# A change to a kernel

A Trainium2 kernel in raw Bass. Each change is traced through the code before it is run; then its result is given, and at the end why.

## The inputs

From the reference program:

~~~python
kernel_name = 'mk_conv_preact_d2_conv_nhwc64_f3f681'
_drawn_inputs = setup_inputs
def setup_inputs(seed: int = 0):
    np.random.seed(seed)
    _w = jnp.asarray
    def _rec_inputs():
        import jax
        import jax.numpy as jnp
        _gk = jax.random.key(seed)
        x = -0.000125 + 0.9999 * jax.random.normal(jax.random.fold_in(_gk, 1), (8, 256, 256, 64), jnp.float32)
        return x
    x = _rec_inputs()
    def _L0_conv_setup():
        import jax, jax.numpy as jnp
        import numpy as np
        N, R, C_IN, C_OUT, MODES = (8, 256, 64, 64, 16)
        key = jax.random.key(seed)
        k1, k2, k3, k4, k5 = jax.random.split(key, 5)
        std = 1.0 / (C_IN * C_OUT) * np.sqrt(2.0)
        return {'X': jax.random.normal(k1, (N, R, R, C_IN), dtype=jnp.float32), 'W_res': jax.random.normal(k2, (C_IN, C_OUT), dtype=jnp.float32) / np.sqrt(C_IN), 'b_res': jax.random.normal(k3, (C_OUT,), dtype=jnp.float32) * 0.01, 'fw0': jax.random.normal(k4, (C_IN, C_OUT, MODES, MODES, 2), dtype=jnp.float32) * std, 'fw1': jax.random.normal(k5, (C_IN, C_OUT, MODES, MODES, 2), dtype=jnp.float32) * std}
    _L0_conv_all = _L0_conv_setup()
    _L0_conv_in = {k: v for k, v in _L0_conv_all.items() if k in ('W_res', 'b_res', 'fw0', 'fw1', )}
    del _L0_conv_all
    def _L1_conv_setup():
        import jax, jax.numpy as jnp
        import numpy as np
        M0F, M0B, M1 = (16, 16, 17)
        key = jax.random.key(seed)
        k1, k2, k3 = jax.random.split(key, 3)
        X = jax.random.normal(k1, (16, 128, 128, 64), dtype=jnp.float32)
        kernel_re = jax.random.uniform(k2, (32, 17, 64, 64), dtype=jnp.float32)
        kernel_im = jax.random.uniform(k3, (32, 17, 64, 64), dtype=jnp.float32)
        return {'X': X, 'kernel_re': kernel_re, 'kernel_im': kernel_im}
    _L1_conv_all = _L1_conv_setup()
    _L1_conv_in = {k: v for k, v in _L1_conv_all.items() if k in ('kernel_re', 'kernel_im', )}
    del _L1_conv_all
    return {
        "x": x,
        "L0_conv_W_res": _L0_conv_in["W_res"],
        "L0_conv_b_res": _L0_conv_in["b_res"],
        "L0_conv_fw0": _L0_conv_in["fw0"],
        "L0_conv_fw1": _L0_conv_in["fw1"],
        "L1_conv_kernel_re": _L1_conv_in["kernel_re"],
        "L1_conv_kernel_im": _L1_conv_in["kernel_im"],
    }
def setup_inputs(seed=0):
    import zlib
    import numpy as np
    out = dict(_drawn_inputs(seed))
    spreads = {}
    factors = {'L0_conv_b_res': 8.0, 'L0_conv_fw0': 64.0, 'L0_conv_fw1': 64.0}
    for name, (base, spread) in spreads.items():
        noise = np.random.default_rng([zlib.crc32(name.encode()), seed]).standard_normal(out[name].shape)
        drawn = base * np.exp(spread * noise) if base else spread * noise
        out[name] = jnp.asarray(drawn.astype(out[name].dtype))
    for name, factor in factors.items():
        out[name] = (out[name] * factor).astype(out[name].dtype)
    return out
~~~

## The kernel

This version passes the check below. Parts that the changes do not touch are left out, as marked.

~~~python
from contextlib import ExitStack
import numpy as np
import concourse.bass as bass
from concourse import mybir
F32 = mybir.dt.float32
F32R = mybir.dt.float32r
ALU = mybir.AluOpType
ACT = mybir.ActivationFunctionType
AX = mybir.AxisListType
P = 128
B, H, W, C = 8, 256, 256, 64
J = W // P
JC = J * C
HALF = H // P
KX = 32
RI = 2
PIX = H * W
EPS = 1e-5
ROWS = 16
CHUNKS = H // ROWS
UNIT = CHUNKS // HALF
NCH = B * CHUNKS
BROWS = 4
BANKS = ROWS // BROWS
NB = BROWS * JC
SLOTS = 4
GC = 4
# ... lines 28 to 31 left out
        self.NG = groups
# ... lines 33 to 39 left out
        self.RR = C // (groups * GC)
# ... lines 41 to 43 left out
def tables():
# ... lines 45 to 53 left out
    for n, lay in enumerate((L0, L1)):
# ... lines 55 to 58 left out
        m = np.tile(np.where(ky == 0, 1.0, 2.0), 2) / PIX
# ... lines 60 to 68 left out
class Tiles:
    def __init__(self, nc, tag):
        self.nc, self.tag, self.stack = nc, tag, ExitStack()
    def __enter__(self):
        return self
    def __exit__(self, *a):
        return self.stack.__exit__(*a)
    def sb(self, name, shape, dt=F32):
        return self.stack.enter_context(self.nc.sbuf_tensor(f"{self.tag}_{name}", shape, dt))
    def ps(self, name, shape):
        return self.stack.enter_context(self.nc.psum_tensor(f"{self.tag}_{name}", shape, F32))
    def sem(self, name):
        return self.stack.enter_context(self.nc.semaphore(f"{self.tag}_{name}"))
    def sems(self, name, n):
        return [self.sem(f"{name}{i}") for i in range(n)]
def settle(eng, sem):
    eng.sem_inc(sem, 1)
def load_rows(eng, dst, src, sem):
    for h in range(0, ROWS, ROWS // 2):
        eng.dma_start(dst[:, h:h + ROWS // 2], src[:, h:h + ROWS // 2]).then_inc(sem, 16)
LOADED = 32
# ... lines 90 to 99 left out
            def _(sp):
                for dst, src in pairs:
                    sp.dma_start(dst[:], src).then_inc(loaded, 16)
                sp.wait_ge(hi_done, 1)
                for j in range(J):
                    sp.dma_start(k["wdiag"][j * C:(j + 1) * C, j * C:(j + 1) * C], d["W_res"]).then_inc(loaded, 16)
                sp.dma_start(k["wres"][:], d["W_res"]).then_inc(loaded, 16)
                sp.dma_start(k["bias"][:], d["b_res"].rearrange("(a c) -> a c", a=1).broadcast_to([B, C])).then_inc(loaded, 16)
                sp.wait_ge(loaded, 16 * (len(pairs) + J + 2))
            @block.vector
            def _(dve):
                nc.vector.memset(k["wdiag"][:], 0.0).then_inc(hi_done, 1)
                dve.wait_ge(loaded, 16 * (len(pairs) + J + 2))
                nc.vector.tensor_copy(hi0[:], raw[0][:]).then_inc(hi_done, 1)
                nc.vector.tensor_copy(k["inv_w1h"][:], raw[1][:]).then_inc(hi_done, 1)
                dve.wait_ge(hi_done, 3)
                nc.vector.tensor_copy(k["inv_w0"][0:C], raw[0][0:C]).then_inc(split, 1)
                nc.vector.tensor_tensor(k["inv_w0"][C:P], raw[0][C:P], hi0[C:P].bitcast(F32), ALU.subtract).then_inc(split, 1)
                nc.vector.tensor_tensor(k["inv_w1l"][:], raw[1][:], k["inv_w1h"][:].bitcast(F32), ALU.subtract).then_inc(split, 1)
def forward_w0(nc, lay, k, x_dram, t_dram, sq, fw_dram, fw_loaded):
    with Tiles(nc, "a") as t:
        x = t.sb("x", [P, SLOTS, ROWS, JC])
        q = t.sb("q", [P, 2, ROWS, JC])
        part = t.sb("part", [P, UNIT, C])
# ... lines 124 to 127 left out
        summed, copied, squared, reduced, final, tick = (t.sem(n) for n in names)
        PAIRS = SLOTS // 2
        N = NCH // SLOTS
        with nc.Block() as block:
            @block.sync
            def _(sp):
                with sp.Fori(0, N) as i:
                    for s in range(SLOTS):
                        if s % 2 == 0:
                            sp.wait_ge(summed, PAIRS * i + s // 2 + 1)
                            settle(sp, tick)
                            sp.wait_ge(squared, SLOTS * i + s + 2)
                        load_rows(sp, x[:, s], x_dram[SLOTS * i + s], loaded[s])
            @block.gpsimd
            def _(pool):
                with pool.Fori(0, N) as i:
                    for r in range(PAIRS):
                        pool.wait_ge(copied, PAIRS * i + r + 1 + 2)
                        for g in range(4):
                            pool.dma_start(t_dram[4 * (PAIRS * i + r) + g], ts[32 * g:32 * g + lay.KYR, r].rearrange("p (h c) -> p h c", c=C)).then_inc(stored[r], 16)
                for r in range(PAIRS):
                    pool.wait_ge(stored[r], 64 * N)
            @block.tensor
            def _(pe):
                pe.sem_inc(summed, PAIRS)
                with pe.Fori(0, N) as i:
                    for r in range(PAIRS):
                        for s in (2 * r, 2 * r + 1):
                            pe.wait_ge(loaded[s], LOADED * (i + 1))
                        pe.wait_ge(copied, PAIRS * i + r + 1)
                        for j in range(J):
                            for g in range(4):
                                s, h = 2 * r + g // 2, 8 * (g % 2)
                                mm = nc.tensor.matmul(tp[32 * g:32 * g + lay.KYR, r], k["fwd_w0"][:, j * lay.KYR:(j + 1) * lay.KYR],
                                                      x[:, s, h:h + 8, j * C:(j + 1) * C], start=(j == 0), stop=(j == J - 1))
                        mm.then_inc(summed, 1)
            @block.scalar
            def _(act):
                act.sem_inc(copied, PAIRS)
                act.sem_inc(squared, SLOTS)
                for half in range(2):
                    for o in range(0, C, C // 4):
                        cols = slice(o * L0.M, (o + C // 4) * L0.M)
                        act.dma_start(k["fw"][half * C:(half + 1) * C, cols], fw_dram[half][:, cols]).then_inc(fw_loaded, 16)
                with act.Fori(0, N) as i:
                    for s in range(SLOTS):
                        act.wait_ge(loaded[s], LOADED * (i + 1))
                        act.wait_ge(reduced, SLOTS * i + s + 1)
                        nc.scalar.activation(q[:, s % 2], x[:, s], ACT.Square).then_inc(squared, 1)
                        if s % 2:
                            r = s // 2
                            act.wait_ge(summed, PAIRS * i + r + 1 + PAIRS)
                            act.wait_ge(stored[r], 64 * i)
                            nc.scalar.activation(ts[:, r], tp[:, r], ACT.Copy).then_inc(copied, 1)
            @block.vector
            def _(dve):
                dve.sem_inc(reduced, 2)
                with dve.Fori(0, B * HALF) as u:
                    for s in range(UNIT):
                        dve.wait_ge(squared, UNIT * u + s + 1 + SLOTS)
                        if s == 0:
                            dve.wait_ge(final, u)
                        nc.vector.tensor_reduce(part[:, s], q[:, s % 2].rearrange("p h (j c) -> p c h j", j=J),
                                                AX.XY, ALU.add).then_inc(reduced, 1)
                    dve.wait_ge(reduced, UNIT * (u + 1) + 2)
                    nc.vector.tensor_reduce(sq[:, u], part[:].rearrange("p n c -> p c n"), AX.X, ALU.add).then_inc(final, 1)
def forward_h(nc, lay, tag, k, t_dram, xh_dram):
    with Tiles(nc, tag) as t:
        u = t.sb("u", [P, 2, HALF, lay.KYR * C])
        xs = t.sb("xs", [2 * KX, 2, lay.KY * C])
        NP = len(lay.pieces)
# ... lines 199 to 201 left out
        with nc.Block() as block:
            @block.sync
            def _(sp):
                with sp.Fori(0, B // 2) as i:
                    for s in range(2):
                        sp.wait_ge(summed, 2 * i + s + 1)
                        for half in range(HALF):
                            sp.dma_start(u[:, s, half], t_dram[HALF * (2 * i + s) + half]).then_inc(loaded[s], 16)
            @block.tensor
            def _(pe):
                pe.sem_inc(summed, 2)
                with pe.Fori(0, B // 2) as i:
                    for s in range(2):
                        pe.wait_ge(loaded[s], 16 * HALF * (i + 1))
                        pe.wait_ge(copied, 2 * i + s + 1)
                        for n, (a, e) in enumerate(lay.pieces):
                            for half in range(HALF):
                                for cs in range(2):
                                    tab = k["fwd_h"][:, (half * 2 + cs) * 2 * KX:(half * 2 + cs + 1) * 2 * KX]
                                    mm = nc.tensor.matmul(ps[0:2 * KX, s, n, 0:(e - a) * C], tab,
                                                          u[:, s, half, (cs * lay.KY + a) * C:(cs * lay.KY + e) * C],
                                                          start=(half == 0 and cs == 0), stop=(half == HALF - 1 and cs == 1))
                        mm.then_inc(summed, 1)
            @block.scalar
            def _(act):
                act.sem_inc(copied, 2)
                with act.Fori(0, B // 2) as i:
                    for s in range(2):
                        act.wait_ge(summed, 2 * i + s + 1 + 2)
                        act.wait_ge(stored[s], 16 * 4 * i)
                        for n, (a, e) in enumerate(lay.pieces):
                            last = nc.scalar.activation(xs[:, s, a * C:e * C], ps[0:2 * KX, s, n, 0:(e - a) * C], ACT.Copy)
                        last.then_inc(copied, 1)
            @block.gpsimd
            def _(pool):
                with pool.Fori(0, B // 2) as i:
                    for s in range(2):
                        pool.wait_ge(copied, 2 * i + s + 1 + 2)
                        for half in range(2):
                            for ri in range(RI):
                                row = ri * KX + half * KX // 2
                                pool.dma_start(xh_dram[half][ri][2 * i + s], xs[row:row + KX // 2, s]).then_inc(stored[s], 16)
                for s in range(2):
                    pool.wait_ge(stored[s], 16 * 4 * (B // 2))
def mix_modes(nc, lay, tag, k, sq, xh_dram, y_dram, weights):
    M, NQ, R, RM = lay.M, lay.NQ, lay.R, lay.RM
    Q2 = 2
    NT = NQ // Q2
    LOOP = (R - 1) // 2
    YS = 4
    with Tiles(nc, tag) as t:
# ... lines 253 to 259 left out
        py = t.ps("py", [P, 2, 512])
        names = ("xl", "statistic_mm", "statistic", "turned", "scaled", "dc", "staged", "mixed", "copied", "zeroed", "ready", "tick")
        S = {n: t.sem(n) for n in names}
# ... lines 263 to 265 left out
        with nc.Block() as block:
            @block.sync
            def _(sp):
                for half in range(2):
                    sp.dma_start(xl[:, :, half], xh_dram[half]).then_inc(S["xl"], 16)
                wt.sync(sp)
            @block.gpsimd
            def _(pool):
                def store(r, z, n):
                    pool.wait_ge(S["ready"], r + 1)
                    for half in range(2):
                        for g in range(4):
                            pool.dma_start(y_dram[half * 4 + g][r], ys[32 * g:32 * g + RI * B, z, half]).then_inc(stored[z], 16)
                with pool.Fori(0, R // YS) as i:
                    for z in range(YS):
                        store(YS * i + z, z, i)
                for r in range(R // YS * YS, R):
                    store(r, r % YS, r // YS)
                for z in range(YS):
                    pool.wait_ge(stored[z], 16 * 8 * len(range(z, R, YS)))
            @block.tensor
            def _(pe):
                pe.sem_inc(S["mixed"], 1)
                pe.wait_ge(S["xl"], 32)
                def turn(q):
                    return nc.tensor.transpose(pt[:, (q // Q2) % 2, (q % Q2) * P:(q % Q2 + 1) * P],
                                               xl[:, q].rearrange("p a c -> p (a c)"), k["ident"][:])
                def mix_round(r, z):
                    wt.tensor(pe, r, z)
                    pe.wait_ge(S["staged"], r + 1)
                    pe.wait_ge(S["copied"], r)
                    settle(pe, S["tick"])
                    for m in range(RM):
                        for part in range(2):
                            for g in range(4):
                                for half in range(2):
                                    rows = slice(half * C, half * C + C)
                                    out = py[32 * g:32 * g + RI * B, half, (z * RM + m) * C:(z * RM + m + 1) * C]
                                    lhs = xr[rows, z, g, m, 1 - part:3 - part]
                                    mm = nc.tensor.matmul(out, lhs, wt.rhs(half, g, m, part, z), start=(part == 0),
                                                          stop=(part == 1), skip_group_check=True)
                    mm.then_inc(S["mixed"], 1)
                pe.wait_ge(S["zeroed"], 1)
                for b in range(B):
                    for half in range(HALF):
                        nc.tensor.matmul(py[0:C, 0, b:b + 1], sq[:, HALF * b + half], k["ones"][:, 0:1], start=(half == 0),
                                         stop=(half == HALF - 1), skip_group_check=True)
                for q in range(Q2):
                    turn(q).then_inc(S["turned"], 1)
                pe.wait_ge(S["statistic"], 2)
                nc.tensor.matmul(py[:, 1, 0:2 * B], k["pairs"][:], st[0:C, DC:SSQ + 1], start=True, stop=True,
                                 skip_group_check=True).then_inc(S["statistic_mm"], 1)
                if lay is L0:
                    pe.wait_ge(S["statistic"], 9)
                    nc.tensor.matmul(py[0:B, 1, 128:128 + C], st[0:C, SHIFT], k["wres"][:], start=True, stop=True,
                                     skip_group_check=True).then_inc(S["statistic_mm"], 1)
                for n in range(1, NT):
                    if n >= 2:
                        pe.wait_ge(S["scaled"], n - 1)
                    for q in range(Q2 * n, Q2 * n + Q2):
                        turn(q).then_inc(S["turned"], 1)
                wt.tensor_start(pe)
                with pe.Fori(0, LOOP) as i:
                    for z in range(2):
                        wt.tensor_next(pe, 2 * i + z + 1, 1 - z, i + z)
                        mix_round(2 * i + z, z)
                for r in range(2 * LOOP, R):
                    if r + 1 < R:
                        wt.tensor_next(pe, r + 1, (r + 1) % 2, (r + 1) // 2)
                    mix_round(r, r % 2)
            @block.scalar
            def _(act):
                act.wait_ge(S["statistic"], 6)
                nc.scalar.activation(st[:, SD], st[:, VAR], ACT.Sqrt).then_inc(S["statistic"], 1)
                wt.scalar(act)
            @block.vector
            def _(dve):
                nc.vector.memset(py[:], 0.0).then_inc(S["zeroed"], 1)
                dve.wait_ge(S["turned"], Q2)
                first = pt[:, 0, 0:P].rearrange("p (r b m) -> p r b m", r=RI, b=B)
                nc.vector.tensor_copy(st[0:C, DC], first[0:C, 0, :, 0]).then_inc(S["statistic"], 1)
                nc.vector.tensor_copy(st[0:C, SSQ], py[0:C, 0, 0:B]).then_inc(S["statistic"], 1)
                dve.wait_ge(S["statistic_mm"], 1)
                n = 1.0 / (2 * PIX)
                nc.vector.tensor_scalar(st[:, MEAN], py[:, 1, 0:B], n, None, ALU.mult).then_inc(S["statistic"], 1)
                nc.vector.tensor_scalar(st[:, EX2], py[:, 1, B:2 * B], n, EPS, ALU.mult, ALU.add).then_inc(S["statistic"], 1)
                dve.wait_ge(S["statistic"], 4)
                nc.vector.tensor_tensor(st[:, MSQ], st[:, MEAN], st[:, MEAN], ALU.mult).then_inc(S["statistic"], 1)
# ... lines 354 to 363 left out
                for n in range(NT):
                    dve.wait_ge(S["turned"], Q2 * (n + 1))
                    for q in range(Q2):
                        for ri in range(RI):
                            src = pt[:, n % 2, q * P:(q + 1) * P].rearrange("p (r b m) -> p r m b", r=RI, b=B)[:, ri]
                            last = nc.vector.tensor_tensor(by_q[:, Q2 * n + q, ri], src, scale, ALU.mult)
                    last.then_inc(S["scaled"], 1)
                dve.wait_ge(S["scaled"], NT)
                dve.wait_ge(S["statistic"], 10)
# ... lines 373 to 383 left out
                def stage(r, z):
                    for m in range(RM):
                        nc.vector.tensor_copy(xr[:, z, :, m, 1:3].rearrange("p g s b -> p g (s b)"), by_round[:, r, :, m])
                        last = nc.vector.tensor_scalar(xr[:, z, :, m, 0], by_round[:, r, :, m, B:2 * B], -1.0, None, ALU.mult)
                    last.then_inc(S["staged"], 1)
                def copy_out(r, z, y, n):
                    dve.wait_ge(S["mixed"], r + 2)
# ... lines 391 to 401 left out
                def round_(r, z, y, n):
                    if not (isinstance(r, int) and r + 1 >= R):
                        dve.wait_ge(S["mixed"], r + 1)
                        stage(r + 1, 1 - z)
                    copy_out(r, z, y, n)
# ... lines 407 to 409 left out
                FULL = (R - 1) // YS
# ... lines 411 to 413 left out
                for r in range(YS * FULL, R):
                    round_(r, r % 2, r % YS, r // YS)
def each_round(eng, lay, body):
    with eng.Fori(0, lay.R // 2) as i:
        for z in range(2):
            body(2 * i + z, z)
    if lay.R % 2:
        body(lay.R - 1, 0)
class weights0:
    def __init__(self, nc, lay, t, k, S):
        self.nc, self.lay, self.k, self.S = nc, lay, k, S
        self.w = t.sb("w", [P, 2, 4 * lay.RM, RI * C])
        self.packed = t.sem("w_packed")
    def sync(self, sp):
        pass
    def tensor_start(self, pe):
        pass
    def tensor_next(self, pe, r, z, n):
        pass
    def tensor(self, pe, r, z):
        pe.wait_ge(self.packed, r + 1)
    def scalar(self, act):
        lay = self.lay
        act.wait_ge(self.k["fw_loaded"], 16 * 8)
        by_round = self.k["fw"][:].rearrange("p (o g r x) -> p r g x o", o=C, g=4, r=lay.R)
        def body(r, z):
            act.wait_ge(self.S["mixed"], r)
            dst = self.w[:, z].rearrange("p (g m) (i o) -> p g (m i) o", g=4, i=RI)
            self.nc.scalar.activation(dst, by_round[:, r], ACT.Copy).then_inc(self.packed, 1)
        each_round(act, lay, body)
    def rhs(self, half, g, m, part, z):
        return self.w[half * C:half * C + C, z, g * self.lay.RM + m, part * C:part * C + C]
class weights1:
    def __init__(self, nc, lay, t, k, S):
        self.nc, self.lay, self.k, self.S = nc, lay, k, S
        self.raw = t.sb("raw", [P, 2, 4 * lay.RM, 2, C])
        self.w = t.sb("w", [P, 2, 4 * lay.RM, P])
        self.ps = t.ps("pw", [P, 4, 512])
        self.loaded = t.sems("w_loaded", 2)
        self.turned, self.copied = t.sem("w_turned"), t.sem("w_copied")
    def sync(self, sp):
        def body(r, z):
            sp.wait_ge(self.turned, 4 * r)
            for ri in range(RI):
                for half in range(2):
                    for g in range(4):
                        sp.dma_start(self.raw[ri * C:(ri + 1) * C, z, 4 * g:4 * g + 4, half],
                                     self.k["kernel"][ri][half * 4 + g][r]).then_inc(self.loaded[z], 16)
        each_round(sp, self.lay, body)
    def tensor_start(self, pe):
        pe.sem_inc(self.turned, 4)
        self.tensor_next(pe, 0, 0, 0)
    def tensor_next(self, pe, r, z, n):
        pe.wait_ge(self.loaded[z], 256 * (n + 1))
        for b in range(4):
            pe.wait_ge(self.copied, 4 * r + b + 1)
            for q in range(4 * b, 4 * b + 4):
                mm = self.nc.tensor.transpose(self.ps[:, b, (q % 4) * P:(q % 4 + 1) * P], self.raw[:, z, q].rearrange("p a c -> p (a c)"), self.k["ident"][:])
            mm.then_inc(self.turned, 1)
    def tensor(self, pe, r, z):
        pe.wait_ge(self.copied, 4 * r + 8)
    def scalar(self, act):
        act.sem_inc(self.copied, 4)
        def body(r, z):
            act.wait_ge(self.S["mixed"], r)
            for b in range(4):
                act.wait_ge(self.turned, 4 * r + b + 5)
                self.nc.scalar.activation(self.w[:, z, 4 * b:4 * b + 4].rearrange("p q c -> p (q c)"), self.ps[:, b],
                                          ACT.Copy).then_inc(self.copied, 1)
        each_round(act, self.lay, body)
    def rhs(self, half, g, m, part, z):
        return self.w[half * C:half * C + C, z, g * self.lay.RM + m, part * C:part * C + C]
class InverseH:
    def __init__(self, nc, lay, t, k, y_dram):
        self.nc, self.lay, self.k, self.y_dram = nc, lay, k, y_dram
        self.gap = lay.LO > lay.KYR
        self.y = t.sb("y", [RI * KX, 2, lay.KY, C])
        self.g = t.sb("g", [P, 2, P, C], F32R)
        self.tab = t.sb("tab", [RI * KX, P])
        self.ps = t.ps("pg", [P, 512])
        self.loaded, self.ready = t.sem("y_loaded"), t.sem("y_ready")
        self.summed, self.hi, self.lo, self.zeroed = (t.sem("g_" + n) for n in ("summed", "hi", "lo", "zeroed"))
        self.doubled = t.sems("g_doubled", 2)
        self.tick, self.tick_sp = t.sem("g_tick"), t.sem("g_tick_sp")
    def load(self, sp, b, v):
        sp.wait_ge(self.summed, self.lay.RR * v + 1)
        settle(sp, self.tick_sp)
        sp.wait_ge(self.ready, 2 * v + 1)
        for cs in range(2):
            for ri in range(RI):
                src = self.y_dram[ri if cs == 0 else 1 - ri][b]
                sp.dma_start(self.y[ri * KX:(ri + 1) * KX, cs].rearrange("p k c -> p (k c)"), src).then_inc(self.loaded, 16)
    def start_tensor(self, pe):
        pe.sem_inc(self.summed, 1)
    def start_vector(self, dve):
        dve.sem_inc(self.lo, 1)
        dve.sem_inc(self.ready, 1)
        if self.gap:
            self.nc.vector.memset(self.g[:].bitcast(F32), 0.0).then_inc(self.zeroed, 1)
    def prepare(self, dve, v, half):
        dve.wait_ge(self.summed, self.lay.RR * v + 1)
        self.nc.vector.tensor_copy(self.tab[:], self.k["inv_h"][:, half * P:(half + 1) * P] if isinstance(half, int)
                                   else self.k["inv_h"][:].rearrange("p (a h) -> p a h", a=HALF)[:, half]).then_inc(self.ready, 1)
        dve.wait_ge(self.loaded, 64 * (v + 1))
        self.nc.vector.tensor_scalar(self.y[0:KX, 1], self.y[0:KX, 1], -1.0, None, ALU.mult).then_inc(self.ready, 1)
    def tensor(self, pe, r, v):
        lay = self.lay
        pe.wait_ge(self.ready, 2 * v + 3)
        pe.wait_ge(self.lo, lay.NG * (lay.RR * v + r) + 1)
        settle(pe, self.tick)
        for cc in range(GC):
            for g in range(lay.NG):
                c = (g * lay.RR + r) * GC + cc
                mm = self.nc.tensor.matmul(self.ps[lay.GP * g:lay.GP * g + lay.KYR, cc * P:(cc + 1) * P],
                                           self.y[:, :, :, c].rearrange("p s k -> p (s k)"), self.tab[:],
                                           start=True, stop=True, skip_group_check=True)
        mm.then_inc(self.summed, 1)
    def piece(self, r, g):
        lay = self.lay
        c = (g * lay.RR + r) * GC
        return self.ps[lay.GP * g:lay.GP * g + lay.KYR].rearrange("p (c h) -> p h c", h=P), slice(c, c + GC)
    def high(self, act, r, g, v, slot):
        lay = self.lay
        if g == 0:
            if self.gap:
                act.wait_ge(self.zeroed, 1)
            act.wait_ge(self.summed, lay.RR * v + r + 2)
        src, cols = self.piece(r, g)
        self.nc.scalar.activation(self.g[0:lay.KYR, slot, :, cols], src, ACT.Copy).then_inc(self.hi, 1)
    def low(self, dve, r, g, v, slot):
        lay = self.lay
        dve.wait_ge(self.hi, lay.NG * (lay.RR * v + r) + g + 1)
        src, cols = self.piece(r, g)
        self.nc.vector.tensor_tensor(self.g[lay.LO:lay.LO + lay.KYR, slot, :, cols], src,
                                     self.g[0:lay.KYR, slot, :, cols].bitcast(F32), ALU.subtract).then_inc(self.lo, 1)
    def complete(self, eng, v):
        eng.wait_ge(self.lo, self.lay.NG * self.lay.RR * (v + 1) + 1)
    def double(self, sp, v, slot):
        self.complete(sp, v)
        rows = 2 * self.lay.LO
        sp.dma_start(self.g[rows:2 * rows, slot].rearrange("p h c -> p (h c)").bitcast(F32),
                     self.g[0:rows, slot].rearrange("p h c -> p (h c)").bitcast(F32)).then_inc(self.doubled[slot], 16)
    def inverse_w1(self, tab, z, slot, row):
        out = z.rearrange("p (h j c) -> p j h c", j=J, c=C)
        for j in range(J):
            mm = self.nc.tensor.matmul(out[:, j], tab[:, j * P:(j + 1) * P], self.g[:, slot, row:row + BROWS],
                                       start=(j == 0), stop=True, skip_group_check=True)
        return mm
    def inverse_w(self, tables, z, slot, row):
        lay = self.lay
        out = z.rearrange("p (h j c) -> p j h c", j=J, c=C)
        for n, tab in enumerate(tables):
            for j in range(J):
                mm = self.nc.tensor.matmul(out[:, j], tab[:, j * P:(j + 1) * P], self.g[0:lay.K, slot, row:row + BROWS],
                                           start=(n == 0 and j == 0), stop=(n == 1), skip_group_check=True)
        return mm
def pixels0(nc, lay, k, x_dram, y_dram, x1_dram, t_dram, sq):
    NU = B * HALF
    STEPS = UNIT * BANKS
    HR = ROWS // 2
    with Tiles(nc, "b") as t:
# ... lines 575 to 578 left out
        part = t.sb("part", [P, 2 * UNIT, C])
        ts = t.sb("ts", [P, 2, 512])
        pt = t.ps("pt", [P, 2, NB])
        z = t.ps("z", [P, BANKS, NB])
        tp = t.ps("tp", [P, 512])
        G = InverseH(nc, lay, t, k, y_dram)
        loaded, x1_stored, t_stored = t.sems("loaded", SLOTS), t.sems("x1_stored", SLOTS), t.sems("t_stored", 2)
        names = ("turned", "turned_copied", "pixels", "silu", "added", "summed", "t_copied", "squared", "reduced", "final")
        turned, turned_copied, pixels, silu, added, summed, t_copied, squared, reduced, final = (t.sem(n) for n in names)
        APART = lay.NG + 2
        sums_at = {2 + APART * r: r for r in range(lay.RR)}
        high_at = {2 + APART * r + 1 + g: (r, g) for r in range(lay.RR) for g in range(lay.NG)}
        low_at = {2 + APART * r + 2 + g: (r, g) for r in range(lay.RR) for g in range(lay.NG)}
        DOUBLE_AT = UNIT - 1
        assert max(low_at) < BANKS * DOUBLE_AT
        def units(eng, body):
            with eng.Fori(0, NU - 1) as u:
                body(u, False)
            body(NU - 1, True)
        with nc.Block() as block:
            @block.sync
            def _(sp):
                for s in range(SLOTS):
                    sp.sem_inc(x1_stored[s], 16)
                for s in range(2):
                    sp.sem_inc(t_stored[s], 32)
                def x1_store(n, s):
                    sp.wait_ge(added, 2 * (n + 1))
                    sp.dma_start(x1_dram[n], x1[:, s % SLOTS].rearrange("p h c -> p (h c)")).then_inc(x1_stored[s % SLOTS], 16)
                def t_store(n, s):
                    sp.wait_ge(t_copied, n + 2)
                    for g in range(2):
                        sp.dma_start(t_dram[2 * n + g], ts[C * g:C * g + L1.KYR, s % 2].rearrange("p (h c) -> p h c", c=C)).then_inc(t_stored[s % 2], 16)
                def unit(u, slot, first, last):
                    if not last:
                        G.load(sp, (u + 1) // HALF, u + 1)
                    for s in range(UNIT):
                        n = UNIT * u + s
                        if not (first and s == 0):
                            sp.wait_ge(added, 2 * n)
                        if not (last and s + 3 >= UNIT):
                            load_rows(sp, x[:, (s + 3) % SLOTS], x_dram[n + 3], loaded[(s + 3) % SLOTS])
                        if not (first and s < 1):
                            x1_store(n - 1, s + SLOTS - 1)
                        if not (first and s < 2):
                            t_store(n - 2, s)
                        if s == DOUBLE_AT and not last:
                            G.double(sp, u + 1, slot)
                G.load(sp, 0, 0)
                for s in range(SLOTS - 1):
                    load_rows(sp, x[:, s], x_dram[s], loaded[s])
                G.double(sp, 0, 0)
                unit(0, 1, True, False)
                with sp.Fori(0, (NU - 2) // 2) as i:
                    unit(2 * i + 1, 0, False, False)
                    unit(2 * i + 2, 1, False, False)
                unit(NU - 1, 0, False, True)
                x1_store(NCH - 1, SLOTS - 1)
                t_store(NCH - 2, 0)
                t_store(NCH - 1, 1)
                for s in range(SLOTS):
                    sp.wait_ge(x1_stored[s], 16 * (NCH // SLOTS + 1))
                for s in range(2):
                    sp.wait_ge(t_stored[s], 32 * (NCH // 2 + 1))
            @block.tensor
            def _(pe):
                pe.sem_inc(summed, SLOTS)
                G.start_tensor(pe)
                for r in range(lay.RR):
                    G.tensor(pe, r, 0)
                def turn(u, i):
                    s, m = i // BANKS, i % BANKS
                    if m == 0:
                        pe.wait_ge(loaded[s % SLOTS], LOADED * (2 * u + s // SLOTS + 1))
                    for h in range(BROWS):
                        tr = nc.tensor.transpose(pt[:, m % 2, h * P:(h + 1) * P], x[:, s % SLOTS, BROWS * m + h], k["ident"][:])
                    tr.then_inc(turned, 1)
                def forward(u, s):
                    n = UNIT * u + s
                    pe.wait_ge(added, 2 * n + 2)
                    pe.wait_ge(t_copied, n + 1)
                    for j in range(J):
                        for g in range(2):
                            mm = nc.tensor.matmul(tp[C * g:C * g + L1.KYR], k["fwd_w1"][:, j * L1.KYR:(j + 1) * L1.KYR],
                                                  x1[:, s % SLOTS, 8 * g:8 * g + 8, j * C:(j + 1) * C], start=(j == 0), stop=(j == J - 1))
                    mm.then_inc(summed, 1)
                def body(u, slot, last):
                    turn(u, 0)
                    pe.wait_ge(G.doubled[slot], 16 * (u // 2 + 1))
                    for i in range(STEPS):
                        s, m = i // BANKS, i % BANKS
                        bank = STEPS * u + i
                        if i + 1 < STEPS:
                            turn(u, i + 1)
                        pe.wait_ge(silu, bank + 1)
                        G.inverse_w1(k["inv_w0"], z[:, m], slot, ROWS * s + BROWS * m)
                        pe.wait_ge(turned_copied, bank + 1)
                        for h in range(BROWS):
                            cols = slice(h * P, (h + 1) * P)
                            mm = nc.tensor.matmul(z[:, m, cols], xt[:, m % 2, cols], k["wscaled"][:, u // HALF],
                                                  start=False, stop=True, skip_group_check=True)
                        mm.then_inc(pixels, 1)
                        if m == 2 and s:
                            forward(u, s - 1)
                        if i in sums_at and not last:
                            G.tensor(pe, sums_at[i], u + 1)
                    forward(u, UNIT - 1)
                with pe.Fori(0, (NU - 2) // 2) as i:
                    body(2 * i, 0, False)
                    body(2 * i + 1, 1, False)
                body(NU - 2, 0, False)
                body(NU - 1, 1, True)
            @block.scalar
            def _(act):
                act.sem_inc(silu, BANKS)
                act.sem_inc(t_copied, 1)
                act.sem_inc(squared, 2 * SLOTS)
                for r in range(lay.RR):
                    for g in range(lay.NG):
                        G.high(act, r, g, 0, 0)
                def square(u, s, half):
                    n = 2 * (UNIT * u + s) + half
                    act.wait_ge(added, n + 1)
                    act.wait_ge(reduced, n + 1)
                    nc.scalar.activation(q[:, half], x1[:, s % SLOTS, HR * half:HR * (half + 1)], ACT.Square).then_inc(squared, 1)
                def t_copy(u, s):
                    act.wait_ge(summed, UNIT * u + s + 1 + SLOTS)
                    act.wait_ge(t_stored[s % 2], 32 * (UNIT // 2) * u + 32 * (s // 2) + 32)
                    for g in range(2):
                        rows = slice(C * g, C * g + L1.KYR)
                        last = nc.scalar.activation(ts[rows, s % 2], tp[rows], ACT.Copy)
                    last.then_inc(t_copied, 1)
                def body(u, last):
                    for i in range(STEPS):
                        s, m = i // BANKS, i % BANKS
                        n = UNIT * u + s
                        act.wait_ge(pixels, STEPS * u + i + 1)
                        if m == 0:
                            act.wait_ge(summed, n + 1)
                            act.wait_ge(squared, 2 * n + 2)
                            act.wait_ge(x1_stored[s % SLOTS], 32 * u + 16 * (s // SLOTS) + 16)
                        nc.scalar.activation(x1[:, s % SLOTS, BROWS * m:BROWS * (m + 1)].rearrange("p h c -> p (h c)"),
                                             z[:, m], ACT.Silu).then_inc(silu, 1)
                        if i in high_at and not last:
                            G.high(act, *high_at[i], u + 1, (u + 1) % 2)
                        if s and m in (0, 2):
                            square(u, s - 1, m // 2)
                        if s and m == 3:
                            t_copy(u, s - 1)
                    square(u, UNIT - 1, 0)
                    square(u, UNIT - 1, 1)
                    t_copy(u, UNIT - 1)
                units(act, body)
            @block.gpsimd
            def _(pool):
                with pool.Fori(0, NU) as u:
                    for s in range(UNIT):
                        for half in range(2):
                            rows = slice(HR * half, HR * (half + 1))
                            pool.wait_ge(silu, BANKS * (UNIT * u + s + 1) + 2 * (half + 1))
                            nc.gpsimd.tensor_tensor(x1[:, s % SLOTS, rows], x1[:, s % SLOTS, rows], x[:, s % SLOTS, rows],
                                                    ALU.add).then_inc(added, 1)
            @block.vector
            def _(dve):
                dve.sem_inc(reduced, 2)
                dve.sem_inc(final, 1)
                G.start_vector(dve)
                G.prepare(dve, 0, 0)
                for r in range(lay.RR):
                    for g in range(lay.NG):
                        G.low(dve, r, g, 0, 0)
                def reduce(u, s, half):
                    if s == 0 and half == 0:
                        dve.wait_ge(final, u + 1)
                    dve.wait_ge(squared, 2 * (UNIT * u + s) + half + 1 + 2 * SLOTS)
                    nc.vector.tensor_reduce(part[:, 2 * s + half], q[:, half].rearrange("p h (j c) -> p c h j", j=J),
                                            AX.XY, ALU.add).then_inc(reduced, 1)
                def body(u, last):
                    for i in range(STEPS):
                        s, m = i // BANKS, i % BANKS
                        dve.wait_ge(turned, STEPS * u + i + 1)
                        nc.vector.tensor_copy(xt[:, m % 2], pt[:, m % 2]).then_inc(turned_copied, 1)
                        if i == 0 and not last:
                            G.prepare(dve, u + 1, (u + 1) % HALF)
                        if i in low_at and not last:
                            G.low(dve, *low_at[i], u + 1, (u + 1) % 2)
                        if s and m == 1:
                            reduce(u, s - 1, 0)
                        if s and m == 3:
                            reduce(u, s - 1, 1)
                    reduce(u, UNIT - 1, 0)
                    reduce(u, UNIT - 1, 1)
                    dve.wait_ge(reduced, 2 * UNIT * (u + 1) + 2)
                    nc.vector.tensor_reduce(sq[:, u], part[:].rearrange("p n c -> p c n"), AX.X, ALU.add).then_inc(final, 1)
                units(dve, body)
def pixels1(nc, lay, k, x1_dram, y_dram, out_dram):
    DEEP = UNIT
    with Tiles(nc, "p") as t:
        x = t.sb("x", [P, DEEP, ROWS, JC])
        z = t.ps("z", [P, 4, NB])
        G = InverseH(nc, lay, t, k, y_dram)
        loaded, stored = t.sems("loaded", DEEP), t.sems("stored", DEEP)
        spectral, added = t.sem("spectral"), t.sem("added")
        tabs = (k["inv_w1h"], k["inv_w1l"])
        NU = B * HALF
        STEPS = UNIT * BANKS
        APART = lay.NG + 1
        sums_at = {1 + APART * r: r for r in range(lay.RR)}
        high_at = {1 + APART * r + g: (r, g) for r in range(lay.RR) for g in range(lay.NG)}
        low_at = {2 + APART * r + g: (r, g) for r in range(lay.RR) for g in range(lay.NG)}
        assert max(low_at) < STEPS
        def units(eng, body):
            with eng.Fori(0, NU - 1) as u:
                body(u, False)
            body(NU - 1, True)
        with nc.Block() as block:
            @block.sync
            def _(sp):
                def body(u, last):
                    for s in range(DEEP):
                        sp.wait_ge(stored[s], 16 * (u + 1))
                        sp.dma_start(x[:, s].rearrange("p h c -> p (h c)"), x1_dram[UNIT * u + s]).then_inc(loaded[s], 16)
                        if s == 0 and not last:
                            G.load(sp, (u + 1) // HALF, u + 1)
                G.load(sp, 0, 0)
                units(sp, body)
            @block.tensor
            def _(pe):
                G.start_tensor(pe)
                for r in range(lay.RR):
                    G.tensor(pe, r, 0)
                def body(u, last):
                    G.complete(pe, u)
                    for i in range(STEPS):
                        pe.wait_ge(added, STEPS * u + i + 1)
                        G.inverse_w(tabs, z[:, i % BANKS], u % 2, BROWS * i).then_inc(spectral, 1)
                        if i in sums_at and not last:
                            G.tensor(pe, sums_at[i], u + 1)
                units(pe, body)
            @block.vector
            def _(dve):
                dve.sem_inc(added, BANKS)
                G.start_vector(dve)
                G.prepare(dve, 0, 0)
                for r in range(lay.RR):
                    for g in range(lay.NG):
                        G.low(dve, r, g, 0, 0)
                def body(u, last):
                    for i in range(STEPS):
                        s, m = i // BANKS, i % BANKS
                        if m == 0:
                            dve.wait_ge(loaded[s], 16 * u + 16)
                        dve.wait_ge(spectral, STEPS * u + i + 1)
                        rows = x[:, s, BROWS * m:BROWS * (m + 1)].rearrange("p h c -> p (h c)")
                        nc.vector.tensor_tensor(rows, rows, z[:, m], ALU.add).then_inc(added, 1)
                        if i == 0 and not last:
                            G.prepare(dve, u + 1, (u + 1) % HALF)
                        if i in low_at and not last:
                            G.low(dve, *low_at[i], u + 1, (u + 1) % 2)
                units(dve, body)
            @block.scalar
            def _(act):
                for s in range(DEEP):
                    act.sem_inc(stored[s], 16)
                for r in range(lay.RR):
                    for g in range(lay.NG):
                        G.high(act, r, g, 0, 0)
                def body(u, last):
                    for i in range(STEPS):
                        s, m = i // BANKS, i % BANKS
                        if i in high_at and not last:
                            G.high(act, *high_at[i], u + 1, (u + 1) % 2)
                        if m == BANKS - 1:
                            act.wait_ge(added, STEPS * u + i + 1 + BANKS)
                            act.dma_start(out_dram[UNIT * u + s], x[:, s]).then_inc(stored[s], 16)
                units(act, body)
                for s in range(DEEP):
                    act.wait_ge(stored[s], 16 * (NU + 1))
def build(nc, d, out):
    def scratch(name, shape):
        return nc.dram_tensor(name, shape, F32, kind="Internal").ap()
# ... lines 860 to 876 left out
        for n, lay in enumerate((L0, L1)):
# ... lines 878 to 882 left out
        sq = t.sb("sq", [P, B * HALF, C])
# ... lines 884 to 897 left out
def kernel(x, L0_conv_W_res, L0_conv_b_res, L0_conv_fw0, L0_conv_fw1, L1_conv_kernel_re, L1_conv_kernel_im):
# ... lines 899 to 905 left out
    for n, a in arrays.items():
        maps[f"in_{n}"] = a
        d[n] = nc.dram_tensor(f"in_{n}", a.shape, mybir.dt.from_np(a.dtype), kind="ExternalInput").ap()
    out = nc.dram_tensor("out", (B, H, W, C), F32, kind="ExternalOutput").ap()
# ... lines 910 to 913 left out
~~~

## The check

Each version is built for the chip and then run in the instruction-level simulator with its race detector on. The run must end, and the outputs must be finite and agree with the reference within bounds. A version can fail by a data race, a semaphore race, a deadlock, NaN or inf, wrong values, a read of memory that it has not written, or a refusal by the build. The simulator fills memory that was never written with NaN and refuses most reads of bytes that still belong to an earlier tile.

## Change 1, to the kernel above

~~~diff
--- before.py
+++ after.py
@@ -588,13 +588,21 @@
         APART = lay.NG + 2
         sums_at = {2 + APART * r: r for r in range(lay.RR)}
         high_at = {2 + APART * r + 1 + g: (r, g) for r in range(lay.RR) for g in range(lay.NG)}
-        low_at = {2 + APART * r + 2 + g: (r, g) for r in range(lay.RR) for g in range(lay.NG)}
+        low_at = {2 + APART * r + 4 + g: (r, g) for r in range(lay.RR) for g in range(lay.NG)}
+        AFTER = {"forward": 6, "square0": 4, "square1": 6, "t_copy": 7, "reduce0": 7, "reduce1": 9}
         DOUBLE_AT = UNIT - 1
         assert max(low_at) < BANKS * DOUBLE_AT
         def units(eng, body):
-            with eng.Fori(0, NU - 1) as u:
-                body(u, False)
-            body(NU - 1, True)
+            body(0, True, False)
+            with eng.Fori(1, NU - 1) as u:
+                body(u, False, False)
+            body(NU - 1, False, True)
+        def due(kinds, step, first=False):
+            for kind in kinds:
+                s, rest = divmod(step - AFTER[kind], BANKS)
+                if rest == 0 and s < UNIT and not (first and s < 0):
+                    yield kind, s
+        TAIL = range(STEPS, STEPS + 2 * BANKS + 2)
         with nc.Block() as block:
             @block.sync
             def _(sp):
@@ -614,6 +622,8 @@
                         G.load(sp, (u + 1) // HALF, u + 1)
                     for s in range(UNIT):
                         n = UNIT * u + s
+                        if s == DOUBLE_AT and not last:
+                            G.double(sp, u + 1, slot)
                         if not (first and s == 0):
                             sp.wait_ge(added, 2 * n)
                         if not (last and s + 3 >= UNIT):
@@ -622,8 +632,6 @@
                             x1_store(n - 1, s + SLOTS - 1)
                         if not (first and s < 2):
                             t_store(n - 2, s)
-                        if s == DOUBLE_AT and not last:
-                            G.double(sp, u + 1, slot)
                 G.load(sp, 0, 0)
                 for s in range(SLOTS - 1):
                     load_rows(sp, x[:, s], x_dram[s], loaded[s])
@@ -662,14 +670,13 @@
                             mm = nc.tensor.matmul(tp[C * g:C * g + L1.KYR], k["fwd_w1"][:, j * L1.KYR:(j + 1) * L1.KYR],
                                                   x1[:, s % SLOTS, 8 * g:8 * g + 8, j * C:(j + 1) * C], start=(j == 0), stop=(j == J - 1))
                     mm.then_inc(summed, 1)
-                def body(u, slot, last):
-                    turn(u, 0)
+                def body(u, slot, first, last):
                     pe.wait_ge(G.doubled[slot], 16 * (u // 2 + 1))
                     for i in range(STEPS):
                         s, m = i // BANKS, i % BANKS
                         bank = STEPS * u + i
-                        if i + 1 < STEPS:
-                            turn(u, i + 1)
+                        if not (last and i + 1 == STEPS):
+                            turn(u + (i + 1) // STEPS, (i + 1) % STEPS)
                         pe.wait_ge(silu, bank + 1)
                         G.inverse_w1(k["inv_w0"], z[:, m], slot, ROWS * s + BROWS * m)
                         pe.wait_ge(turned_copied, bank + 1)
@@ -678,16 +685,19 @@
                             mm = nc.tensor.matmul(z[:, m, cols], xt[:, m % 2, cols], k["wscaled"][:, u // HALF],
                                                   start=False, stop=True, skip_group_check=True)
                         mm.then_inc(pixels, 1)
-                        if m == 2 and s:
-                            forward(u, s - 1)
+                        for _, c in due(["forward"], i, first):
+                            forward(u, c)
                         if i in sums_at and not last:
                             G.tensor(pe, sums_at[i], u + 1)
-                    forward(u, UNIT - 1)
+                turn(0, 0)
+                body(0, 0, True, False)
                 with pe.Fori(0, (NU - 2) // 2) as i:
-                    body(2 * i, 0, False)
-                    body(2 * i + 1, 1, False)
-                body(NU - 2, 0, False)
-                body(NU - 1, 1, True)
+                    body(2 * i + 1, 1, False, False)
+                    body(2 * i + 2, 0, False, False)
+                body(NU - 1, 1, False, True)
+                for i in TAIL:
+                    for _, c in due(["forward"], i):
+                        forward(NU - 1, c)
             @block.scalar
             def _(act):
                 act.sem_inc(silu, BANKS)
@@ -708,7 +718,10 @@
                         rows = slice(C * g, C * g + L1.KYR)
                         last = nc.scalar.activation(ts[rows, s % 2], tp[rows], ACT.Copy)
                     last.then_inc(t_copied, 1)
-                def body(u, last):
+                def x1_work(u, i, first):
+                    for kind, c in due(["square0", "square1", "t_copy"], i, first):
+                        t_copy(u, c) if kind == "t_copy" else square(u, c, int(kind[-1]))
+                def body(u, first, last):
                     for i in range(STEPS):
                         s, m = i // BANKS, i % BANKS
                         n = UNIT * u + s
@@ -721,14 +734,10 @@
                                              z[:, m], ACT.Silu).then_inc(silu, 1)
                         if i in high_at and not last:
                             G.high(act, *high_at[i], u + 1, (u + 1) % 2)
-                        if s and m in (0, 2):
-                            square(u, s - 1, m // 2)
-                        if s and m == 3:
-                            t_copy(u, s - 1)
-                    square(u, UNIT - 1, 0)
-                    square(u, UNIT - 1, 1)
-                    t_copy(u, UNIT - 1)
+                        x1_work(u, i, first)
                 units(act, body)
+                for i in TAIL:
+                    x1_work(NU - 1, i, False)
             @block.gpsimd
             def _(pool):
                 with pool.Fori(0, NU) as u:
@@ -751,9 +760,16 @@
                     if s == 0 and half == 0:
                         dve.wait_ge(final, u + 1)
                     dve.wait_ge(squared, 2 * (UNIT * u + s) + half + 1 + 2 * SLOTS)
-                    nc.vector.tensor_reduce(part[:, 2 * s + half], q[:, half].rearrange("p h (j c) -> p c h j", j=J),
+                    nc.vector.tensor_reduce(part[:, 2 * (s % UNIT) + half], q[:, half].rearrange("p h (j c) -> p c h j", j=J),
                                             AX.XY, ALU.add).then_inc(reduced, 1)
-                def body(u, last):
+                def x1_work(u, i, first):
+                    for kind, c in due(["reduce0", "reduce1"], i, first):
+                        reduce(u, c, int(kind[-1]))
+                        if kind == "reduce1" and c % UNIT == UNIT - 1:
+                            v = u + c // UNIT
+                            dve.wait_ge(reduced, 2 * UNIT * (v + 1) + 2)
+                            nc.vector.tensor_reduce(sq[:, v], part[:].rearrange("p n c -> p c n"), AX.X, ALU.add).then_inc(final, 1)
+                def body(u, first, last):
                     for i in range(STEPS):
                         s, m = i // BANKS, i % BANKS
                         dve.wait_ge(turned, STEPS * u + i + 1)
@@ -762,15 +778,10 @@
                             G.prepare(dve, u + 1, (u + 1) % HALF)
                         if i in low_at and not last:
                             G.low(dve, *low_at[i], u + 1, (u + 1) % 2)
-                        if s and m == 1:
-                            reduce(u, s - 1, 0)
-                        if s and m == 3:
-                            reduce(u, s - 1, 1)
-                    reduce(u, UNIT - 1, 0)
-                    reduce(u, UNIT - 1, 1)
-                    dve.wait_ge(reduced, 2 * UNIT * (u + 1) + 2)
-                    nc.vector.tensor_reduce(sq[:, u], part[:].rearrange("p n c -> p c n"), AX.X, ALU.add).then_inc(final, 1)
+                        x1_work(u, i, first)
                 units(dve, body)
+                for i in TAIL:
+                    x1_work(NU - 1, i, False)
 def pixels1(nc, lay, k, x1_dram, y_dram, out_dram):
     DEEP = UNIT
     with Tiles(nc, "p") as t:
~~~

### Trace

1. The hunks, in order.
 - `low_at` moves from +2 to +4; `AFTER`, `due` and `TAIL` are new; `units` peels unit 0.
 - Sync: `G.double` moves to the head of `s == 7` (`g`, `lo`, `doubled`).
 - PE: `turn` runs on into the next unit (`pt`, `loaded`, `turned`); `forward` goes through `due` (`tp`, `summed`); unit 0 is peeled, with a tail.
 - ACT: squares and `t_copy` go through `x1_work` (`q`, `ts`, `squared`, `t_copied`).
 - DVE: `part` index `s % UNIT`; reduces and the `sq[:, v]` sum are deferred (`reduced`, `final`).

2. Constants: UNIT=8, BANKS=4, STEPS=32, SLOTS=4, NU=16, NCH=128. NG·RR=16. The old assert needs 2+(NG+2)(RR-1)+2+NG-1 < 28; NG=4, RR=4 gives 25, while NG=2 gives 33 and NG=1 more. With NG=4 the new maximum is 2+18+4+3=27 < 28, so the assert holds.

3. Does `due` emit each job once?
 - `forward`: `step-6` is 4c, so step 4c+6, for c = 0 to 6 as before. At step 2, divmod(-4,4)=(-1,0) gives `forward(u,-1)`, chunk 8u-1.
 - `square0` is at 4c+4, `square1` at 4c+6, `t_copy` at 4c+7. Their -1 cases fall at steps 0, 2 and 3.
 - `reduce0` is at 4c+7 (-1 at step 3); `reduce1` at 4c+9 (-2 at step 1, -1 at step 5).
 - Unit 0 drops negatives. TAIL 32..41 gives square0(7) at 32, reduce1(6) at 33, forward(7) and square1(7) at 34, t_copy(7) and reduce0(7) at 35, reduce1(7) at 37. `s < UNIT` drops c=8. Every job appears once and in order.

4. Unit coverage. ACT and DVE run 0, then Fori 1..14, then 15. PE runs 0, then `2*i+1`, `2*i+2` for i=0..6 (1..14), then 15. PE slots are 0, then 1/0, then 1. Sync doubles 0 into slot 0, unit 1 into slot 1, unit 2 into slot 0, as before. `16 * (u // 2 + 1)` gives 16 for u=1, 32 for u=2 and 128 for u=15. Matches.

5. Negative indices. `x1[:, s % SLOTS]` with s=-1 is slot 3, the same as chunk 7. `t_copy(u,-1)`: `s % 2`=1, threshold 128u+32·(-1)+32=128u; the old form for unit u-1, s=7 was 128(u-1)+96+32=128u. `summed` becomes 8u+4, equal to the old 8(u-1)+7+5. `part` uses indices 13, 14, 15 for (-2,1), (-1,0), (-1,1). Exact.

6. Final sum. At step 5, c=-1: `c % UNIT`=7, `v = u - 1`, wait `reduced` ≥ 16u+2, which is all 16u reduces plus the initial 2. The first overwrite of `part` is reduce(u,0,0) at step 7, which waits `final` ≥ u+1 (initial 1 plus u sums). That increment came at step 5 of the same queue, so it neither hangs nor races. The tail gives v=15.

7. Is `q` safe? square n waits `reduced` ≥ n+1, with initial 2, so reduce n-2 has completed. reduce n waits `squared` ≥ n+9. Later reduces could form a cycle: square0(c) at ACT 4c+4 needs reduce0(c-1) at DVE 4c+3, and square1(c) at ACT 4c+6 needs reduce1(c-1) at DVE 4c+5. DVE 4c+3 in turn needs square0(c-1) at ACT 4c, and DVE 4c+5 needs square1(c-1) at ACT 4c+2. The indices strictly fall, so no cycle. In the tail, square1(7) needs reduce1(6) at DVE 33, which needs ACT 30.

8. Slot reuse of x1. ACT step 12 writes slot 3 (chunk 8u+3) and waits `summed` ≥ 8u+4, meaning forward(8u-1), now at PE step 2; `squared` ≥ 16u+8, meaning both squares of chunk 8u-1, at ACT steps 0 and 2; and `x1_stored[3]`, whose store is at sync s=0. These three readers are covered.

9. `turn(u+1, 0)` at PE step 31 writes `pt[:,0]`, last read by DVE step 30; PE waited `turned_copied` for bank 30 at its step 30. It waits `loaded[0]` ≥ 32(2u+3). Chunk 8u+8 is loaded at sync s=5, before the double, after `added` covers chunk 8u+4 (ACT step 19). Reachable. `xt[:,0]` for the next unit is overwritten after `turned` of that turn, which follows step 30's matmuls on PE; the Trainium skill's TensorE page states that matmuls complete in program order.

10. The delayed low against G.tensor: does PE wait on something behind itself? `G.tensor` r=1 at PE step 8 waits `lo` ≥ 16v+5, i.e. low(0,3), now DVE step 9. DVE 9 needs `turned` of step 9, issued by `turn(u, i + 1)` at the head of PE step 8, before G.tensor. The low also needs high(0,3) at ACT step 6, and PE has passed 6. Among DVE's earlier waits are reduce0(0) at 7 (ACT 4) and reduce1(-1) at 5 (ACT 2). It closes by one turn. The same holds for PE 14 with DVE 15 (high at ACT 12) and PE 20 with DVE 21 (ACT 18). ACT 12's waits are step 8's and reduce1(0) at DVE 9. At PE 14, forward(2) precedes G.tensor and needs ACT 11; ACT 9 holds high(1,0), which needs G.tensor(1) at PE 8, already issued. No loop.

11. PSUM bank `pg`: high g+1 may run beside low g. They sit in different 32-partition quadrants (`lay.GP * g`, four groups); the Trainium skill's PSUM page measured different quadrants of one bank as clean. The same quadrant is ordered by `hi`, and the next matmul by `lo`.

12. Moved `G.double`. Its wait is `lo` ≥ 16(u+2)+1, DVE step 27 of unit u. DVE 27 needs chunk 8u+6, loaded at s=3. high(3,3) at ACT 24 needs x1 stores up to chunk 8u+2 (sync s=3) and t_copy(4) at 23 needs t_store(8u+2) (s=4). All lie before s=7. Destination rows 64:128 of slot (u+1)%2 were read by PE in unit u-1; `turned` of unit u follows those matmuls, and DVE's `lo` follows `turned`, so ordered.

13. Unit start. DVE step 0 `prepare` waits for `G.load`, first in the sync unit. Sync's preceding s=7 needs chunk 8u-2 added and t_copy of chunk 8u-3, both ACT step 27 of the previous unit. t_store(8u-1) at s=1 needs t_copy(-1) at ACT step 3, which needs forward(-1) at PE 2 and `t_stored[1]` ≥ 128u, met by the store of chunk 8u-3 at the previous s=7. Closed.

14. Peeled unit 0 calls `prepare(dve, 1, 1)` with an int half, taking `inv_h[:, 128:256]`. The other branch's `(a h)` view at a=1 names the same columns. `u - 1` in `sq[:, v]` is an expression like sync's `n - 1`.

15. Weighing: no fault found. The riskiest place is PE step 8 waiting for DVE step 9, closed by `turn(u + (i + 1) // STEPS, (i + 1) % STEPS)` issued first. The riskiest access is the late read of x1 slot 3, closed by `act.wait_ge(summed, n + 1)` and its neighbours. `__init__` is partly left out; the assert rules out NG=1 and NG=2, and NG=4 is taken as likely. The forecast is a pass.

Verdict before the run: it passes the check (chance of passing: 90 in 100).

### Result

The version passed the check.

## Why change 1 passed

A near version deadlocked:

~~~text
DeadlockException: Deadlock detected!
simulate(): machine quiescent with 23 timeline(s) still parked — deadlock:
  Core 0: DVE waits for an instruction of its own.
  The program has branches, so an instruction said to be still to come may never run.
  Core 0: DVE is stuck at I-10238 (FusedRegOps, just before kernel.py:770): b_reduced (Sem167) is 16 and must be >= 18. DVE I-6054 (TensorReduce, kernel.py:766) adds 1 on each pass of its loop, and DVE is stuck in that loop at I-10238; 33 more instructions would add to it.
[cut]
~~~

From that version to this one (the hunks that bear on the fault; 4 others are left out):

~~~diff
--- before.py
+++ after.py
@@ -598,11 +598,10 @@
                 body(u, False, False)
             body(NU - 1, False, True)
-        def at(step, first):
-            due = {}
-            for kind, when in AFTER.items():
-                s, rest = divmod(step - when, BANKS)
+        def due(kinds, step, first=False):
+            for kind in kinds:
+                s, rest = divmod(step - AFTER[kind], BANKS)
                 if rest == 0 and s < UNIT and not (first and s < 0):
-                    due[kind] = s
-            return due
+                    yield kind, s
+        TAIL = range(STEPS, STEPS + 2 * BANKS + 2)
         with nc.Block() as block:
             @block.sync
@@ -766,7 +763,11 @@
                     nc.vector.tensor_reduce(part[:, 2 * (s % UNIT) + half], q[:, half].rearrange("p h (j c) -> p c h j", j=J),
                                             AX.XY, ALU.add).then_inc(reduced, 1)
-                def finish(u):
-                    dve.wait_ge(reduced, 2 * UNIT * (u + 1) + 2)
-                    nc.vector.tensor_reduce(sq[:, u], part[:].rearrange("p n c -> p c n"), AX.X, ALU.add).then_inc(final, 1)
+                def x1_work(u, i, first):
+                    for kind, c in due(["reduce0", "reduce1"], i, first):
+                        reduce(u, c, int(kind[-1]))
+                        if kind == "reduce1" and c % UNIT == UNIT - 1:
+                            v = u + c // UNIT
+                            dve.wait_ge(reduced, 2 * UNIT * (v + 1) + 2)
+                            nc.vector.tensor_reduce(sq[:, v], part[:].rearrange("p n c -> p c n"), AX.X, ALU.add).then_inc(final, 1)
                 def body(u, first, last):
                     for i in range(STEPS):
@@ -778,14 +779,8 @@
                         if i in low_at and not last:
                             G.low(dve, *low_at[i], u + 1, (u + 1) % 2)
-                        due = at(i, first)
-                        for half in range(2):
-                            if f"reduce{half}" in due:
-                                reduce(u, due[f"reduce{half}"], half)
-                                if half and due["reduce1"] < 0:
-                                    finish(u - 1)
+                        x1_work(u, i, first)
                 units(dve, body)
-                reduce(NU - 1, UNIT - 1, 0)
-                reduce(NU - 1, UNIT - 1, 1)
-                finish(NU - 1)
+                for i in TAIL:
+                    x1_work(NU - 1, i, False)
 def pixels1(nc, lay, k, x1_dram, y_dram, out_dram):
     DEEP = UNIT
~~~

The easiest place to break is the closing sum over `part`. With `"reduce1": 9` and BANKS = 4, two half-1 reduces of one unit fall in the next one: chunk 6 at step 1 (`c` = -2) and chunk 7 at step 5 (`c` = -1). The sum may follow only the second. `c % UNIT == UNIT - 1` ensures this: -2 % 8 is 6, -1 % 8 is 7.

The near version tested `if half and due["reduce1"] < 0`, true for both, so it called `finish(u - 1)` at step 1. At u = 1, the initial 2 plus seven half-0 and seven half-1 reduces give 16. `finish(0)` waits for 2·8·1 + 2 = 18, and the two missing reduces stand later on the same DVE queue. The message gives exactly 16, 18 and "DVE waits for an instruction of its own". The rule comes from the code and message: an in-order queue cannot pass a wait whose increments it issues later.

The near tail also issued only chunk 7's two reduces and left out chunk 6's half 1, due at step 33. That second fault was masked by the first hang (not run alone); `TAIL`, steps 32 to 41, supplies that reduce.

On a chip. No chip run of this version is shown, and a pass in the simulator leaves that open.

The trace in hindsight. The forecast was right. Steps 3, 5 and 6 decided it: they place `reduce1` at steps 1, 5, 33 and 37, and put the sum at step 5 with 16u+2.

Step 10 is false in "ACT 12's waits are step 8's and reduce1(0) at DVE 9". `square0(2)` at ACT 12 needs `reduce0(1)` at DVE 11; `reduce1(0)` is needed at ACT 10. Both stand where no cycle forms.

Step 12 is false in "`turned` of unit u follows those matmuls". `turn(u, 0)` is now issued at PE step 31 of unit u-1, before that step's `inverse_w1`. From `turn(u, 1)` on it holds, and the last low waits for step 27.

Rows 64:128 and the quadrants in step 11 rest on left-out `LO` and `GP`. The pass settles the deadlock doubts in the simulator.

To carry over. When per-chunk work is deferred past a loop boundary, list every negative index each job takes in the next unit and tie the closing wait to the last one alone; then check that the tail issues each deferred job.
